# A change to a kernel

A Trainium2 kernel in raw Bass. Each change is traced through the code before it is run; then its result is given, and at the end why.

## The inputs

The reference program's inputs, by name, type and shape:

~~~text
L0_attn_x: float32 [2, 2048, 256]
L0_attn_ln1_w: float32 [256]
L0_attn_ln1_b: float32 [256]
L0_attn_ln2_w: float32 [256]
L0_attn_ln2_b: float32 [256]
L0_attn_in_proj_w: float32 [1024, 256]
L0_attn_conv_w: float32 [512, 1, 4]
L0_attn_conv_b: float32 [512]
L0_attn_x_proj_w: float32 [160, 512]
L0_attn_dt_proj_w: float32 [512, 128]
L0_attn_dt_proj_b: float32 [512]
L0_attn_A_log: float32 [512, 16]
L0_attn_D_skip: float32 [512]
L0_attn_out_proj_w: float32 [256, 512]
L0_attn_ff_proj_w: float32 [1024, 256]
L0_attn_ff_out_w: float32 [256, 512]
L0_ffn_router_w: float32 [256, 8]
L0_ffn_Wa: float32 [8, 256, 128]
L0_ffn_Wb: float32 [8, 128, 256]
~~~

## The kernel

This version passes the check below. Parts that the changes do not touch are left out, as marked.

~~~python
import math
from contextlib import ExitStack
import concourse.bass as bass
from concourse import mybir
B, L, DM, DI, S, TAPS, DTR, HID = 2, 2048, 256, 512, 16, 4, 128, 1024
NE, RANK = 8, 128
P = 128
T = 256
SUB = T // P
KM = DM // P
NJ = DI // P
NC = L // T
G = 4
NG = S // G
# ... lines 15 to 21 stand in the diff
BANKS_BX = 3
F1 = HID // 2 // P
# ... lines 24 to 36 stand in the diff
LINKS_BACK = 2
LINKS_TAIL = 10
def count(per_step, step, k):
    c, b = step
    value = c * (2 * per_step) + (per_step * b + k)
    return max(value, 0) if isinstance(value, int) else value
def is_first(step):
    return isinstance(step[0], int) and step == (0, 0)
def is_last(step):
    return isinstance(step[0], int) and step == (NC - 1, B - 1)
# ... lines 47 to 52 left out
def bx_bank(fill):
    return fill % BANKS_BX
def bx_before(fill):
    return fill - BANKS_BX if fill >= BANKS_BX else (30, 31, 29)[fill] - FILLS
# ... lines 57 to 83 stand in the diff
        iteration((c - 1, 0), (c - 1, 1), (c, 0), (c, 1), (c + 1, 0))
        iteration((c - 1, 1), (c, 0), (c, 1), (c + 1, 0), (c + 1, 1))
    iteration(None, None, None, None, (0, 0))
    iteration(None, None, None, (0, 0), (0, 1))
    iteration(None, None, (0, 0), (0, 1), (1, 0))
    iteration(None, (0, 0), (0, 1), (1, 0), (1, 1))
    pair(1)
    with eng.Fori(2, NC - 2) as c:
        pair(c)
    pair(NC - 2)
    iteration((NC - 2, 0), (NC - 2, 1), (NC - 1, 0), (NC - 1, 1), None)
    iteration((NC - 2, 1), (NC - 1, 0), (NC - 1, 1), None, None)
    iteration((NC - 1, 0), (NC - 1, 1), None, None, None)
    iteration((NC - 1, 1), None, None, None, None)
def mamba_moe(nc, x, params, w_in, w_x, w_dt, w_out, w_ff, w_fo, w_a, w_b, w_r, bc_scratch, cw_scratch, out):
# ... lines 99 to 105 left out
    with ctx:
        def sb(name, shape):
            return ctx.enter_context(nc.sbuf_tensor(name, shape, f32))
        def sem(name):
            return ctx.enter_context(nc.semaphore(name))
        par = sb("par", [P, NPAR])
        w_in_sb = sb("w_in_sb", [P, KM, 2 * DI])
        w_x_sb = sb("w_x_sb", [P, NJ, DTR + 2 * S])
# ... lines 114 to 120 left out
        ident = sb("ident", [P, P])
# ... lines 122 to 131 left out
        uT = sb("uT", [P, B, KM, T])
# ... lines 133 to 135 left out
        xc = sb("xc", [P, B, NJ, T])
# ... lines 137 to 142 left out
        low = sb("low", [P, T])
        bc = sb("bc", [2 * S, T])
# ... lines 145 to 147 left out
        BT = sb("BT", [P, B, SUB, S])
        uTs = sb("uTs", [P, B, SUB, DI])
        sz = sb("sz", [P, B, SUB, DI])
        bxT = sb("bxT", [P, RX, SUB, DI])
        bC = sb("bC", [P, RINGG, G, T])
        dA = sb("dA", [P, RA, NJ, T])
        h = sb("h", [P, 3, NJ, T])
        hC = sb("hC", [P, RC, NJ, T])
        state = sb("state", [P, B, NJ, S])
# ... lines 157 to 159 left out
        x1 = sb("x1", [P, SUB, DM])
# ... lines 161 to 184 left out
        psx = [ctx.enter_context(nc.psum_tensor(f"psx{i}", [P, PAIR, T], f32)) for i in range(BANKS_BX)]
        psy = [ctx.enter_context(nc.psum_tensor(f"psy{i}", [P, DI], f32)) for i in range(SUB)]
        psf = ctx.enter_context(nc.psum_tensor("psf", [P, 2, T], f32))
        psb = ctx.enter_context(nc.psum_tensor("psb", [P, 2, T], f32))
        pst = ctx.enter_context(nc.psum_tensor("pst", [P, 2, T], f32))
        loaded = {k: sem(f"loaded_{k}") for k in ("par", "in", "x", "dt", "out", "ff", "fo", "a", "b", "r")}
# ... lines 191 to 194 left out
        filled_in, filled_dt, filled_back, filled_tail = (sem("filled_in"), sem("filled_dt"), sem("filled_back"),
                                                          sem("filled_tail"))
        xf_loaded, xb_loaded, xk_copied = sem("xf_loaded"), sem("xb_loaded"), sem("xk_copied")
        stats = [sem(f"stats{k}") for k in range(3)]
        lnv_done = [sem(f"lnv_done{k}") for k in range(4)]
        rstd_done = [sem(f"rstd_done{k}") for k in range(4)]
        xn_done, un_done, uT_done = sem("xn_done"), sem("un_done"), sem("uT_done")
        halo_kept, edge_made, edge_summed, edge_added = (sem("halo_kept"), sem("edge_made"), sem("edge_summed"),
                                                         sem("edge_added"))
        tap0_done, conv_tap, xc_done = sem("tap0_done"), sem("conv_tap"), sem("xc_done")
        low_done, bc_done, bc_stored = sem("low_done"), sem("bc_done"), sem("bc_stored")
# ... lines 206 to 212 stand in the diff
        yg_done, yg_moved = sem("yg_done"), sem("yg_moved")
        x1_done, x1x_done, vn_done, vT_done = sem("x1_done"), sem("x1x_done"), sem("vn_done"), sem("vT_done")
        gate_done, hg_done = sem("gate_done"), sem("hg_done")
        x2_done, xe_done, eT_done = sem("x2_done"), sem("xe_done"), sem("eT_done")
        nrm_done, lnn_done, rn_done = sem("nrm_done"), sem("lnn_done"), sem("rn_done")
        lg_done, lgm_done, pr_done = sem("lg_done"), sem("lgm_done"), sem("pr_done")
        cw_done, cT_done, cw_stored, cbc_loaded = sem("cw_done"), sem("cT_done"), sem("cw_stored"), sem("cbc_loaded")
        hE_done, fin_done, out_stored = sem("hE_done"), sem("fin_done"), sem("out_stored")
# ... lines 221 to 224 left out
        def in_fill(name, m):
            return count(len(IN_UNITS), m, IN_UNITS.index(name) + 1)
        def dt_fill(name, m):
            return count(len(DT_UNITS), m, DT_UNITS.index(name) + 1)
# ... lines 229 to 234 left out
        def _(sp):
            def flat(w):
                return w[:, :, :].rearrange("p k m -> p (k m)") if len(w.shape) == 3 else w[:, :]
            def value(v):
                if not isinstance(v, int):
                    sp.compute_val(v)
                return v
            def load_x(m):
                copied = value(count(1, m, 0))
# ... lines 244 to 247 left out
            for key, dst, src in (("in", w_in_sb, w_in), ("x", w_x_sb, w_x), ("dt", w_dt_sb, w_dt)):
                sp.dma_start(flat(dst), src).then_inc(loaded[key], 16)
            late = [("out", w_out_sb, w_out), ("ff", w_ff_sb, w_ff), ("fo", w_fo_sb, w_fo), ("r", w_r_sb, w_r),
                    ("a", w_a_sb, w_a), ("b", w_b_sb, w_b)]
            def load_c(m, g, multiplied):
                sp.wait_ge(hc_done, multiplied)
                sp.dma_start(bC[:, g % RINGG], bc_scratch[m[1]][g * G:(g + 1) * G, :].partition_broadcast(P)
                             ).then_inc(c_loaded[g % RINGG], 16)
# ... lines 256 to 271 stand in the diff
                    sp.wait_ge(xn_done, made)
                    sp.dma_start(xk[:, m[1]], xn[:, m[1]]).then_inc(xk_copied, 16)
                if s == 13:
                    stored = value(count(16, m, 16))
                    multiplied = value(count(S, m, G * (1 - RINGG)))
                    sp.wait_ge(bc_stored, stored)
                    load_c(m, 0, multiplied)
            def main(s, n, part):
                if part == 0 and s in (0, 4, 8):
                    load_c(n, 1 + s // 4, value(count(S, n, G * (2 + s // 4 - RINGG))))
            def back(s, m):
                if s == 1:
                    added = value(count(1, m, 0))
# ... lines 285 to 291 stand in the diff
                    sp.wait_ge(cT_done, made)
                    sp.dma_start(cw_scratch, cT[:, :]).then_inc(cw_stored, 16)
                    sp.wait_ge(cw_stored, stored)
                    sp.wait_ge(filled_tail, weighed)
                    sp.dma_start(cbc[:, :, :], cw_scratch.partition_broadcast(P)).then_inc(cbc_loaded, 16)
                if s == 15:
                    sp.wait_ge(loaded["par"], 16)
# ... lines 299 to 305 stand in the diff
            nc.gpsimd.memset(ident[:, :], 0.0).then_inc(ident_zero, 1)
            pool.wait_ge(ident_zero, 1)
            nc.gpsimd.affine_select(out=ident[:, :], in_=ident[:, :], compare_op=ALU.not_equal, fill=1.0,
# ... lines 309 to 316 left out
            def value(v):
                if not isinstance(v, int):
                    pool.compute_val(v)
                return v
# ... lines 321 to 325 left out
            def enter(s, m):
                b = m[1]
                if s == 2:
# ... lines 329 to 336 left out
                    copied = value(count(16, m, -16))
# ... lines 338 to 344 left out
                if s == 3:
# ... lines 346 to 355 left out
                    for k in range(1, TAPS - 1):
                        n = TAPS - 1 - k
# ... lines 358 to 364 stand in the diff
            def ready(s, m):
                b = m[1]
                if s == 8:
                    pool.wait_ge(sp_fix, count(1, m, 1))
                    nc.gpsimd.tensor_tensor(sp_l[:, :, :], sp_l[:, :, :], sp_e[:, :, :], ALU.subtract
                                            ).then_inc(sp_rest, 1)
                if s == 9:
                    pool.wait_ge(relu_done, count(2, m, 2))
                    pool.wait_ge(sp_rest, count(1, m, 1))
                    nc.gpsimd.tensor_tensor(dt[:, b], dt[:, b], sp_l[:, :, :], ALU.add).then_inc(dt_done, 1)
                if s == 10:
                    pool.wait_ge(dt_done, count(1, m, 1))
                    pool.wait_ge(xc_done, count(1, m, 1))
                    nc.gpsimd.tensor_tensor(u[:, :, :], dt[:, b], xc[:, b], ALU.mult).then_inc(u_done, 1)
            def weigh_u(s, n):
# ... lines 380 to 399 stand in the diff
                if s == 7:
                    weighed, scaled = value(count(1, m, 0)), value(count(1, m, 1))
                    pool.wait_ge(ident_ready, 1)
                    pool.wait_ge(cw_done, weighed)
                    pool.wait_ge(rstd_done[2], scaled)
                    normalise(1, nx, x1, vn_done)
                if s == 11:
                    pool.wait_ge(xb_loaded, count(16, m, 16))
                    pool.wait_ge(x1_done, count(1, m, 1))
                    nc.gpsimd.tensor_tensor(xb[:, :, :], x1[:, :, :], xb[:, :, :], ALU.add).then_inc(x1x_done, 1)
                if s == 15:
                    turned, scaled = value(back_fill("vT", m)), value(count(1, m, 1))
                    pool.wait_ge(ident_ready, 1)
# ... lines 413 to 428 stand in the diff
                nc.scalar.activation(lnv[k][:, :], var, ACT.Ln, bias=eps_c[:, :]).then_inc(lnv_done[k], 1)
                act.wait_ge(lnv_done[k], count(1, m, 1))
                return nc.scalar.activation(rstd[k][:, :], lnv[k][:, :], ACT.Exp, scale=-0.5)
            def enter(s, m):
# ... lines 433 to 448 left out
                if s in (4, 5):
                    i = s - 4
                    act.wait_ge(skip_added, count(1, m, -1))
                    act.wait_ge(filled_in, in_fill(f"x{i}", m))
# ... lines 453 to 457 left out
                    if is_first(m):
                        act.wait_ge(halo_zero, 1)
# ... lines 460 to 477 stand in the diff
                    act.wait_ge(filled_dt, dt_fill(f"dt{i}", m))
                    for k in range(2):
                        j = 2 * i + k
                        nc.scalar.activation(sp_e[:, j, :], psf[:, k, :], ACT.Abs, bias=pcol(C_DTB + j))
                        last = nc.scalar.activation(dt[:, b, j, :], psf[:, k, :], ACT.Relu, bias=pcol(C_DTB + j))
                    last.then_inc(relu_done, 1)
                if s == 5:
# ... lines 485 to 506 stand in the diff
                if s in (13, 14):
                    j = s - 13
                    act.wait_ge(bxT_pool, count(len(POOL_STATES), m, -len(POOL_STATES)))
                    act.wait_ge(bxT_act, count(S - len(POOL_STATES), m, len(POOL_STATES) - S))
# ... lines 511 to 526 stand in the diff
                if s == 0:
                    act.wait_ge(dt_done, count(1, n, 1))
                    if is_first(n):
                        act.wait_ge(a_ready, 1)
                act.wait_ge(scan_done, count(FILLS, n, HALVES * (s + 1 - RA)))
                for j in range(NJ):
                    last = nc.scalar.activation(dA[:, s % RA, j, :], dt[:, n[1], j, :], ACT.Exp,
                                                scale=neg_a[:, j, s:s + 1])
# ... lines 535 to 559 stand in the diff
                if s in (3, 4):
                    i = s - 3
                    act.wait_ge(filled_back, back_fill(f"YG{i}", m))
                    nc.scalar.activation(yg[:, 2 * i:2 * i + 2, :], (psb, pst)[i][:, :, :], ACT.Copy).then_inc(yg_moved, 1)
# ... lines 564 to 576 stand in the diff
                        use_log_exp()
                if s == 15:
# ... lines 579 to 585 stand in the diff
                    act.wait_ge(nrm_done, count(1, m, 1))
                    nc.scalar.activation(lnn[:, :], nrm[:, 2, :], ACT.Ln, scale=float(2 ** LIFT)).then_inc(lnn_done, 1)
                    act.wait_ge(lnn_done, count(1, m, 1))
                    nc.scalar.activation(rn[:, :], lnn[:, :], ACT.Exp, scale=-0.5, bias=lift_c[:, :]).then_inc(rn_done, 1)
                if s == 3:
                    act.wait_ge(lgm_done, count(1, m, 1))
                    nc.scalar.activation(pr[:, :, :], lgm[:, :, :], ACT.Exp).then_inc(pr_done, 1)
                if s == 5:
# ... lines 594 to 600 stand in the diff
            nc.vector.memset(lift_c[:, :], 0.5 * LIFT * math.log(2.0)).then_inc(consts_ready, 1)
            nc.vector.memset(one_c[:, :], 1.0).then_inc(consts_ready, 1)
            nc.vector.memset(eps2_c[:, :], EPS * EPS).then_inc(consts_ready, 1)
            dve.wait_ge(loaded["par"], 16)
            dve.wait_ge(ln_one_ready, 1)
            dve.wait_ge(a_exp, 1)
            nc.vector.tensor_scalar(neg_a[:, :, :], neg_a[:, :, :], -1.0, None, ALU.mult).then_inc(a_ready, 1)
# ... lines 608 to 625 left out
            def enter(s, m):
                if s == 0:
                    dve.wait_ge(un_done, count(1, m, 0))
                    dve.wait_ge(xf_loaded, count(16, m, 16))
                    norm_stats(0, xf, "in", m)
                if s == 5:
                    add_taps(0, (1, 2, 3), m)
                if s == 6:
                    add_taps(1, (1, 2), m)
                if s == 7:
                    add_taps(1, (3,), m)
            def add_taps(i, taps, m):
                if taps[0] == 1:
                    dve.wait_ge(halo_kept, count(2, m, i + 1))
                for tap in taps:
                    k = TAPS - 1 - tap
                    for j in (2 * i, 2 * i + 1):
# ... lines 643 to 646 left out
                        nc.vector.scalar_tensor_tensor(out=acc[:, j, tap:], in0=psf[:, j % 2, 0:T - tap],
                                                       scalar=pcol(C_CONVW + j * TAPS + k), in1=acc[:, j, tap:],
                                                       op0=ALU.mult, op1=ALU.add).then_inc(conv_tap, 1)
            def ready(s, m):
                if s == 8:
                    dve.wait_ge(sp_ln, count(1, m, 1))
                    nc.vector.scalar_tensor_tensor(out=sp_l[:, :, :], in0=sp_l[:, :, :], scalar=ln_one[:, :],
                                                   in1=sp_e[:, :, :], op0=ALU.subtract, op1=ALU.add)
# ... lines 655 to 674 stand in the diff
                    dve.wait_ge(y_summed, count(S, m, S))
                    dve.wait_ge(sz_done, count(1, m, 1))
                    for j in range(SUB):
                        nc.vector.tensor_tensor(ygt[:, j, :], psy[j][:, :], sz[:, b, j, :], ALU.mult).then_inc(yg_done, 1)
                if s == 6:
                    dve.wait_ge(filled_back, back_fill("op", m))
                    dve.wait_ge(xk_copied, count(16, m, 16))
                    nc.vector.tensor_tensor(x1[:, :, :], xk[:, b], psb[:, :, :], ALU.add).then_inc(x1_done, 1)
# ... lines 683 to 697 left out
            def tail(s, m):
# ... lines 699 to 701 left out
                    link("tail", m, nc.vector.scalar_tensor_tensor(out=nrm[:, 0, :], in0=mv[2][:, :, 1],
                                                                   scalar=float(DM), in1=rstd[3][:, :], op0=ALU.mult,
                                                                   op1=ALU.mult))
                    link("tail", m, nc.vector.tensor_tensor(nrm[:, 1, :], nrm[:, 0, :], rstd[3][:, :], ALU.mult))
# ... lines 706 to 718 left out
                if s == 3:
# ... lines 720 to 723 left out
                    link("tail", m, nc.vector.tensor_tensor(eq, p_j, p_e, ALU.is_equal))
                    if is_first(m):
                        dve.wait_ge(earlier_ready, 1)
                    link("tail", m, nc.vector.tensor_tensor(eq, eq,
                                                            earlier[:, :, :].unsqueeze(1).to_broadcast([P, SUB, NE, NE]),
# ... lines 729 to 735 stand in the diff
                    link("tail", m, nc.vector.reciprocal(rden[:, :], den[:, :]))
# ... lines 737 to 744 stand in the diff
                    nc.vector.tensor_tensor(cbc[:, 2 * i:2 * i + 2, :], cbc[:, 2 * i:2 * i + 2, :], pst[:, :, :],
                                            ALU.mult).then_inc(hE_done, 1)
# ... lines 747 to 753 stand in the diff
            pe.wait_ge(ident_ready, 1)
            def value(v):
                if not isinstance(v, int):
                    pe.compute_val(v)
                return v
# ... lines 759 to 775 left out
            def enter(s, m):
                b = m[1]
                if s == 3:
                    pe.wait_ge(relu_done, count(2, m, 0))
                    pe.wait_ge(un_done, count(1, m, 1))
                    transposes(psf, un).then_inc(filled_in, 1)
                if s == 4:
                    first(m, "in")
                    pe.wait_ge(uT_done, count(1, m, 1))
                    project(psf, w_in_sb, uT[:, b], KM, [0, P]).then_inc(filled_in, 1)
# ... lines 786 to 809 stand in the diff
                    if is_last(m):
# ... lines 811 to 829 stand in the diff
                    pe.wait_ge(uTs_done, count(2, m, 1))
                    turn_u(1).then_inc(filled_dt, 1)
# ... lines 832 to 834 left out
            def step_sizes(i):
                for k in range(2):
# ... lines 837 to 845 stand in the diff
                flat = psf[:, :, :].rearrange("p k t -> p (k t)")
                for i in range(NJ):
                    last = nc.tensor.transpose(flat[:, i * P:(i + 1) * P], u[:, i, j * P:(j + 1) * P], ident[:, :])
                return last
            def fill_bx(s, i, n):
                fill = HALVES * s + i
                if i == 0:
                    on_pool, made = bx_maker(s)
                    if on_pool:
                        pe.wait_ge(bxT_pool, count(len(POOL_STATES), n, made + 1))
                    else:
                        pe.wait_ge(bxT_act, count(S - len(POOL_STATES), n, made + 1))
                pe.wait_ge(scan_done, count(FILLS, n, bx_before(fill) + 1))
                for k in range(PAIR):
# ... lines 860 to 866 stand in the diff
                pe.wait_ge(yg_done, count(2, n, 0))
                for j in range(SUB):
                    for i in range(NJ):
                        last = mm(psy[j][:, i * P:(i + 1) * P], sk[:, i, j * P:(j + 1) * P], ident[:, :],
                                  is_transpose=True, start=i == 0, stop=False, skip_group_check=True)
                last.then_inc(skip_added, 1)
            def sum_states(s, n):
                pe.wait_ge(hc_done, count(S, n, s + 1))
                for j in range(SUB):
                    for i in range(NJ):
                        last = mm(psy[j][:, i * P:(i + 1) * P], hC[:, s % RC, i, j * P:(j + 1) * P], ident[:, :],
                                  is_transpose=True, start=False, stop=s == S - 1, skip_group_check=True)
                last.then_inc(y_summed, 1)
# ... lines 880 to 885 stand in the diff
                    if s >= 2:
                        sum_states(s - 2, n)
            def back(s, m):
                if s in (0, 1):
# ... lines 890 to 895 stand in the diff
                    turn_y(1, pst).then_inc(filled_back, 1)
                if s == 4:
                    first(m, "out")
                    pe.wait_ge(yg_moved, count(2, m, 2))
# ... lines 900 to 917 stand in the diff
                    pe.wait_ge(hg_done, count(2, m, 1))
                    project(psb, w_ff_sb, nT, KM, [2 * P, 3 * P]).then_inc(filled_back, 1)
# ... lines 920 to 923 left out
                if s == 13:
                    project_tokens(psb, hg, w_fo_sb, F1, 1).then_inc(filled_back, 1)
# ... lines 926 to 931 left out
            def tail(s, m):
                if s == 0:
                    pe.wait_ge(xe_done, count(1, m, 1))
                    transposes(psb, nx).then_inc(filled_tail, 1)
                if s == 1:
                    first(m, "r")
                    pe.wait_ge(fin_done, count(1, m, 0))
                    pe.wait_ge(eT_done, count(1, m, 1))
                    for j in range(SUB):
                        for k in range(KM):
# ... lines 942 to 956 stand in the diff
                    else:
# ... lines 958 to 963 left out
                if s == 13:
# ... lines 965 to 971 stand in the diff
    from concourse.bass_utils import run_bass_kernel_spmd
# ... lines 973 to 1007 left out
~~~

## The check

Each version is built for the chip and then run in the instruction-level simulator with its race detector on. The run must end, and the outputs must be finite and agree with the reference within bounds. A version can fail by a data race, a semaphore race, a deadlock, NaN or inf, wrong values, a read of memory that it has not written, or a refusal by the build. The simulator fills memory that was never written with NaN and refuses most reads of bytes that still belong to an earlier tile. The race detector takes semaphore waits and drains, with what follows from them, as order. Queue order serves between TensorE's matmuls and transposes, except in the row-tile case below; on another engine it does not order a compute instruction's write after an earlier compute instruction's read, whatever the distance. It also counts as data races, when nothing orders them, two engines on one PSUM bank and 32-partition quadrant, reads included; two matmuls from different row tiles of one tiling mode into one bank and quadrant; and two Pool instructions in which different Q7 cores both read or both write the same 16 partitions, the cores being counted from each operand's start partition. A wait on an engine's compute instruction covers its earlier compute instructions. Most reads of SBUF or PSUM bytes last written under another tensor's name are refused, padding included.

## Change 1, to the kernel above

~~~diff
--- before.py
+++ after.py
@@ -15,7 +15,7 @@
 RINGG = 2
 RA = 4
 RC = 4
-RX = 2
+RX = 3
 HALVES = 2
 PAIR = NJ // HALVES
 FILLS = S * HALVES
@@ -24,13 +24,13 @@
 EPS = 1e-5
 NORM_FLOOR = 1e-12
 LIFT = 20
-POOL_STATES = (3, 8, 11, 14)
+POOL_STATES = (4, 6, 14, 15)
 C_CONVW, C_CONVB, C_DTB, C_DSKIP, C_ALOG = 0, NJ * TAPS, NJ * TAPS + NJ, NJ * TAPS + 2 * NJ, NJ * TAPS + 3 * NJ
 C_LN1W = C_ALOG + NJ * S
 C_LN1B, C_LN2W, C_LN2B = C_LN1W + KM, C_LN1W + 2 * KM, C_LN1W + 3 * KM
 NPAR = C_LN1W + 4 * KM
-IN_UNITS = ["uT", "x0", "x1", "low"]
-DT_UNITS = ["dt0", "dt1", "z0", "BT", "z1", "UT0", "UT1"]
+IN_UNITS = ["uT", "x0", "x1", "bc", "low"]
+DT_UNITS = ["dt0", "dt1", "z1", "BT", "UT0", "UT1"]
 BACK_UNITS = ["YG0", "YG1", "op", "vT", "G0", "G1", "A0", "A1", "fo"]
 TAIL_UNITS = ["xeT", "rt", "cT", "wa0", "wa1", "wa2", "wa3", "wb"]
 LINKS_IN = 1
@@ -57,27 +57,24 @@
 def bx_maker(s):
     on_pool = s in POOL_STATES
     return on_pool, sum((k in POOL_STATES) == on_pool for k in range(s))
-def h_slot(s):
+def made_at(s):
+    return s - 3 if s < S - 1 else S - 3
+def ring(s):
     return s % 3 if s < S - 1 else 1
-def h_before(s):
+def ring_before(s):
     if s == S - 1:
         return S - 3
     return s - 3 if s >= 3 else (12, 15, 14)[s] - S
-def drive(eng, enter, ready, main, back, tail, back_first=False):
+def drive(eng, order, enter, ready, main, back, tail):
     def iteration(t, k, n, r, e):
+        stages = {"enter": (enter, e), "ready": (ready, r), "back": (back, k), "tail": (tail, t)}
         for s in range(S):
             if n:
                 main(s, n, 0)
-            if t:
-                tail(s, t)
-            if k and back_first:
-                back(s, k)
-            if r:
-                ready(s, r)
-            if e:
-                enter(s, e)
-            if k and not back_first:
-                back(s, k)
+            for name in order:
+                stage, step = stages[name]
+                if step:
+                    stage(s, step)
             if n:
                 main(s, n, 1)
     def pair(c):
@@ -206,7 +203,8 @@
         c_loaded = [sem(f"c_loaded{i}") for i in range(RINGG)]
         relu_done, sp_exp, sp_ln = sem("relu_done"), sem("sp_exp"), sem("sp_ln")
         sp_fix, sp_rest, dt_done, u_done = sem("sp_fix"), sem("sp_rest"), sem("dt_done"), sem("u_done")
-        BT_done, uTs_done, z_copied, sz_done = sem("BT_done"), sem("uTs_done"), sem("z_copied"), sem("sz_done")
+        BT_done, uTs_done, z1_copied, sz_done = sem("BT_done"), sem("uTs_done"), sem("z1_copied"), sem("sz_done")
+        z0_filled, z0_copied = sem("z0_filled"), sem("z0_copied")
         bxT_pool, bxT_act, bx_filled = sem("bxT_pool"), sem("bxT_act"), sem("bx_filled")
         exp_done, scan_done, state_saved = sem("exp_done"), sem("scan_done"), sem("state_saved")
         hc_done, skip_added, y_summed = sem("hc_done"), sem("skip_added"), sem("y_summed")
@@ -256,16 +254,16 @@
             def enter(s, m):
                 if s == 4 and not is_last(m):
                     load_x(following(m))
-                if s == 15 and is_first(m):
-                    for key, dst, src in late:
-                        sp.dma_start(flat(dst), src).then_inc(loaded[key], 16)
-            def ready(s, m):
-                if s == 2:
+                if s == 13:
                     spread, made = value(count(16 * NG // RINGG, m, -16 * NG // RINGG)), value(count(1, m, 1))
                     for i in range(RINGG):
                         sp.wait_ge(c_loaded[i], spread)
                     sp.wait_ge(bc_done, made)
                     sp.dma_start(bc_scratch[m[1]], bc[S:2 * S, :]).then_inc(bc_stored, 16)
+                if s == 15 and is_first(m):
+                    for key, dst, src in late:
+                        sp.dma_start(flat(dst), src).then_inc(loaded[key], 16)
+            def ready(s, m):
                 if s == 8:
                     gone, made = value(count(1, m, -1)), value(count(1, m, 1))
                     sp.wait_ge(x1_done, gone)
@@ -285,7 +283,7 @@
                     sp.wait_ge(x2_done, added)
                     sp.dma_start(xb[:, :, :], x_v[m[0], m[1]]).then_inc(xb_loaded, 16)
             def tail(s, m):
-                if s == 6:
+                if s == 5:
                     spread, made = value(count(16, m, 0)), value(count(1, m, 1))
                     stored, weighed = value(count(16, m, 16)), value(count(len(TAIL_UNITS), m, 0))
                     sp.wait_ge(cbc_loaded, spread)
@@ -299,7 +297,7 @@
                     done = value(count(1, m, 1))
                     sp.wait_ge(fin_done, done)
                     sp.dma_start(out_v[m[0], m[1]], x2[:, m[1]]).then_inc(out_stored, 16)
-            drive(sp, enter, ready, main, back, tail)
+            drive(sp, ("tail", "back", "ready", "enter"), enter, ready, main, back, tail)
             sp.wait_ge(out_stored, 16 * B * NC)
         @block.gpsimd
         def _(pool):
@@ -358,7 +356,7 @@
                         nc.gpsimd.tensor_tensor(edge[:, 0, :, 0:n], edge[:, 0, :, 0:n], edge[:, k, :, 0:n], ALU.add
                                                 ).then_inc(edge_summed, 1)
                         pool.wait_ge(edge_summed, count(TAPS - 2, m, k))
-                if s == 8:
+                if s == 9:
                     pool.wait_ge(conv_tap, count(NJ * (TAPS - 1), m, NJ * (TAPS - 1)))
                     nc.gpsimd.tensor_tensor(acc[:, :, 0:TAPS - 1], acc[:, :, 0:TAPS - 1], edge[:, 0], ALU.add
                                             ).then_inc(edge_added, 1)
@@ -380,20 +378,22 @@
                 if s == POOL_STATES[0]:
                     pool.wait_ge(BT_done, count(1, n, 1))
                     pool.wait_ge(uTs_done, count(2, n, 2))
-                pool.wait_ge(bx_filled, count(FILLS, n, HALVES * (s - RX + 1)))
-                nc.gpsimd.tensor_tensor(bxT[:, s % RX], uTs[:, n[1]],
+                pool.wait_ge(bx_filled, count(FILLS, n, HALVES * (ring_before(s) + 1)))
+                nc.gpsimd.tensor_tensor(bxT[:, ring(s)], uTs[:, n[1]],
                                         BT[:, n[1], :, s:s + 1].to_broadcast([P, SUB, DI]), ALU.mult
                                         ).then_inc(bxT_pool, 1)
             def main(s, n, part):
-                if part == 0 and s + 2 in POOL_STATES:
-                    weigh_u(s + 2, n)
+                if part == 0:
+                    for k in POOL_STATES:
+                        if made_at(k) == s:
+                            weigh_u(k, n)
                 if part == 1:
                     g = s // G
                     pool.wait_ge(scan_done, count(FILLS, n, HALVES * (s + 1)))
                     if s % G == 0:
                         pool.wait_ge(c_loaded[g % RINGG], count(16 * NG // RINGG, n, 16 * (g // RINGG + 1)))
                     pool.wait_ge(y_summed, count(S, n, s + 1 - RC))
-                    nc.gpsimd.tensor_tensor(hC[:, s % RC], h[:, h_slot(s)],
+                    nc.gpsimd.tensor_tensor(hC[:, s % RC], h[:, ring(s)],
                                             bC[:, g % RINGG, s % G:s % G + 1, :].to_broadcast([P, NJ, T]),
                                             ALU.mult).then_inc(hc_done, 1)
             def back(s, m):
@@ -413,16 +413,15 @@
                     pool.wait_ge(filled_back, turned)
                     pool.wait_ge(rstd_done[3], scaled)
                     normalise(2, nx, x2[:, m[1]], xe_done)
-            drive(pool, enter, ready, main, back, lambda s, m: None)
+            drive(pool, ("back", "ready", "enter"), enter, ready, main, back, lambda s, m: None)
         @block.scalar
         def _(act):
             def use_log_exp():
                 nc.scalar.preload_act_table_set("natural_log_exp_and_others")
             act.wait_ge(loaded["par"], 16)
             act.wait_ge(consts_ready, 4)
-            nc.scalar.preload_act_table_set("natural_log")
+            use_log_exp()
             nc.scalar.activation(ln_one[:, :], one_c[:, :], ACT.Ln).then_inc(ln_one_ready, 1)
-            use_log_exp()
             nc.scalar.activation(neg_a[:, :, :], par[:, C_ALOG:C_ALOG + NJ * S].rearrange("p (j s) -> p j s", s=S),
                                  ACT.Exp).then_inc(a_exp, 1)
             def inv_std(k, var, m):
@@ -460,18 +459,20 @@
                     act.wait_ge(edge_made, count(1, m, 1))
                     nc.scalar.activation(halo[:, b, 2 * i:2 * i + 2], psf[:, :, T - TAPS + 1:T], ACT.Copy
                                          ).then_inc(halo_kept, 1)
-                if s == 9:
+                if s == 10:
                     act.wait_ge(edge_added, count(1, m, 1))
                     nc.scalar.activation(xc[:, b, :, :], acc[:, :, :], ACT.Silu).then_inc(xc_done, 1)
                     if isinstance(m[0], int) and m[0] == 0:
                         use_log_exp()
+                if s == 12:
+                    act.wait_ge(bc_stored, count(16, m, 0))
+                    act.wait_ge(filled_in, in_fill("bc", m))
+                    nc.scalar.activation(bc[:, :], psf[0:2 * S, 1, :], ACT.Copy).then_inc(bc_done, 1)
             def ready(s, m):
                 b = m[1]
                 if s == 0:
                     act.wait_ge(filled_in, in_fill("low", m))
                     nc.scalar.activation(low[:, :], psf[:, 0, :], ACT.Copy).then_inc(low_done, 1)
-                    act.wait_ge(bc_stored, count(16, m, 0))
-                    nc.scalar.activation(bc[:, :], psf[0:2 * S, 1, :], ACT.Copy).then_inc(bc_done, 1)
                 if s in (1, 2):
                     i = s - 1
                     act.wait_ge(sp_rest, count(1, m, 0))
@@ -485,22 +486,20 @@
                     act.wait_ge(relu_done, count(2, m, 2))
                     nc.scalar.activation(sp_e[:, :, :], sp_e[:, :, :], ACT.Exp, scale=-1.0).then_inc(sp_exp, 1)
                 if s == 6:
-                    nc.scalar.preload_act_table_set("natural_log")
                     act.wait_ge(sp_exp, count(1, m, 1))
                     act.wait_ge(filled_dt, count(len(DT_UNITS), m, 0))
                     nc.scalar.activation(sp_l[:, :, :], sp_e[:, :, :], ACT.Ln, bias=one_c[:, :]).then_inc(sp_ln, 1)
-                    use_log_exp()
-                if s == 10:
+                if s == 9:
                     act.wait_ge(filled_dt, dt_fill("BT", m))
                     nc.scalar.activation(BT[:, b], psf[:, 0, 0:SUB * S].rearrange("p (j s) -> p j s", s=S), ACT.Copy
                                          ).then_inc(BT_done, 1)
-                if s in (8, 11):
-                    j = 0 if s == 8 else 1
+                if s == 8:
                     act.wait_ge(yg_done, count(2, m, -2))
-                    act.wait_ge(filled_dt, dt_fill(f"z{j}", m))
-                    nc.scalar.activation(sz[:, b, j, :], psf[:, :, :].rearrange("p k t -> p (k t)"), ACT.Copy
-                                         ).then_inc(z_copied, 1)
+                    act.wait_ge(filled_dt, dt_fill("z1", m))
+                    nc.scalar.activation(sz[:, b, 1, :], psf[:, :, :].rearrange("p k t -> p (k t)"), ACT.Copy
+                                         ).then_inc(z1_copied, 1)
                 if s == 12:
+                    act.wait_ge(xc_done, count(1, m, 1 if is_last(m) else 2))
                     for j in range(NJ):
                         last = nc.scalar.activation(sk[:, j, :], xc[:, b, j, :], ACT.Copy, scale=pcol(C_DSKIP + j))
                     last.then_inc(skip_ready, 1)
@@ -511,16 +510,21 @@
                     act.wait_ge(filled_dt, dt_fill(f"UT{j}", m))
                     nc.scalar.activation(uTs[:, b, j, :], psf[:, :, :].rearrange("p k t -> p (k t)"), ACT.Copy
                                          ).then_inc(uTs_done, 1)
-                if s in (14, 15):
-                    weigh_u(s - 14, m)
-                    decay(s - 14, m)
+                if s >= 13:
+                    made(s - S, m)
+            def made(turn, n):
+                for k in range(S):
+                    if made_at(k) == turn and k not in POOL_STATES:
+                        weigh_u(k, n)
+                if turn + 3 < S:
+                    decay(turn + 3, n)
             def weigh_u(s, n):
                 if s == 0:
                     act.wait_ge(BT_done, count(1, n, 1))
                     act.wait_ge(uTs_done, count(2, n, 2))
-                act.wait_ge(bx_filled, count(FILLS, n, HALVES * (s - RX + 1)))
+                act.wait_ge(bx_filled, count(FILLS, n, HALVES * (ring_before(s) + 1)))
                 for j in range(SUB):
-                    last = nc.scalar.activation(bxT[:, s % RX, j, :], uTs[:, n[1], j, :], ACT.Copy,
+                    last = nc.scalar.activation(bxT[:, ring(s), j, :], uTs[:, n[1], j, :], ACT.Copy,
                                                 scale=BT[:, n[1], j, s:s + 1])
                 last.then_inc(bxT_act, 1)
             def decay(s, n):
@@ -535,25 +539,28 @@
                 last.then_inc(exp_done, 1)
             def keep_state(s, n):
                 act.wait_ge(scan_done, count(FILLS, n, HALVES * (s + 1)))
-                nc.scalar.activation(state[:, n[1], :, s:s + 1], h[:, h_slot(s), :, T - 1:T], ACT.Copy
+                nc.scalar.activation(state[:, n[1], :, s:s + 1], h[:, ring(s), :, T - 1:T], ACT.Copy
                                      ).then_inc(state_saved, 1)
             def gate(i, m):
                 act.wait_ge(filled_back, back_fill(f"G{i}", m))
                 nc.scalar.activation(hg[:, 2 * i:2 * i + 2, :], psb[:, :, :], ACT.Silu).then_inc(gate_done, 1)
             def main(s, n, part):
+                if part == 0 and s == 3:
+                    act.wait_ge(yg_done, count(2, n, -2))
+                    act.wait_ge(z0_filled, count(1, n, 1))
+                    nc.scalar.activation(sz[:, n[1], 0, :], psb[:, :, :].rearrange("p k t -> p (k t)"), ACT.Copy
+                                         ).then_inc(z0_copied, 1)
                 if part == 1:
                     if s > 0:
                         keep_state(s - 1, n)
-                    if s == 9:
-                        act.wait_ge(z_copied, count(2, n, 2))
+                    if s == 10:
+                        act.wait_ge(z0_copied, count(1, n, 1))
+                        act.wait_ge(z1_copied, count(1, n, 1))
                         nc.scalar.activation(sz[:, n[1]], sz[:, n[1]], ACT.Silu).then_inc(sz_done, 1)
                         if not is_first(n):
                             gate(1, prev(n))
                         use_log_exp()
-                    if s + 2 < S:
-                        if s + 2 not in POOL_STATES:
-                            weigh_u(s + 2, n)
-                        decay(s + 2, n)
+                    made(s, n)
             def back(s, m):
                 if s == 0:
                     keep_state(S - 1, m)
@@ -564,13 +571,13 @@
                 if s == 7:
                     act.wait_ge(stats[1], count(1, m, 1))
                     inv_std(2, mv[1][:, :, 1], m).then_inc(rstd_done[2], 1)
-                if s == 8:
+                if s == 9:
                     act.wait_ge(filled_back, back_fill("vT", m))
                     for k in range(KM):
                         last = nc.scalar.activation(nT[:, k, :], psb[:, k, :], ACT.Identity, scale=pcol(C_LN2W + k),
                                                     bias=pcol(C_LN2B + k))
                     last.then_inc(vT_done, 1)
-                if s == 9:
+                if s == 10:
                     gate(0, m)
                     if is_last(m):
                         gate(1, m)
@@ -579,7 +586,7 @@
                     act.wait_ge(stats[2], count(1, m, 1))
                     inv_std(3, mv[2][:, :, 1], m).then_inc(rstd_done[3], 1)
             def tail(s, m):
-                if s == 0:
+                if s == 1:
                     act.wait_ge(filled_tail, tail_fill("xeT", m))
                     nc.scalar.activation(eT[:, :, :], psb[:, :, :], ACT.Copy).then_inc(eT_done, 1)
                 if s == 1:
@@ -594,7 +601,7 @@
                     act.wait_ge(filled_tail, tail_fill("cT", m))
                     act.wait_ge(cw_stored, count(16, m, 0))
                     nc.scalar.activation(cT[:, :], pst[0:NE, 0, :], ACT.Copy).then_inc(cT_done, 1)
-            drive(act, enter, ready, main, back, tail)
+            drive(act, ("tail", "back", "ready", "enter"), enter, ready, main, back, tail)
         @block.vector
         def _(dve):
             nc.vector.memset(eps_c[:, :], EPS).then_inc(consts_ready, 1)
@@ -655,20 +662,18 @@
                     nc.vector.tensor_scalar(sp_e[:, :, :], sp_e[:, :, :], 1.0, -1.0, ALU.add, ALU.add
                                             ).then_inc(sp_fix, 1)
             def main(s, n, part):
-                b, r = n[1], h_slot(s)
-                if part == 1:
+                b, r = n[1], ring(s)
+                if part == 0:
                     dve.wait_ge(exp_done, count(S, n, s + 1))
-                    dve.wait_ge(hc_done, count(S, n, h_before(s) + 1))
-                    dve.wait_ge(state_saved, count(S, n, h_before(s) + 1))
-                    for i in range(HALVES):
-                        fill = HALVES * s + i
-                        dve.wait_ge(bx_filled, count(FILLS, n, fill + 1))
-                        for k in range(PAIR):
-                            j = PAIR * i + k
-                            last = nc.vector.tensor_tensor_scan(h[:, r, j, :], dA[:, s % RA, j, :],
-                                                                psx[bx_bank(fill)][:, k, :], state[:, b, j, s:s + 1],
-                                                                ALU.mult, ALU.add)
-                        last.then_inc(scan_done, 1)
+                    dve.wait_ge(hc_done, count(S, n, ring_before(s) + 1))
+                    dve.wait_ge(state_saved, count(S, n, ring_before(s) + 1))
+                fill = HALVES * s + part
+                dve.wait_ge(bx_filled, count(FILLS, n, fill + 1))
+                for k in range(PAIR):
+                    j = PAIR * part + k
+                    last = nc.vector.tensor_tensor_scan(h[:, r, j, :], dA[:, s % RA, j, :], psx[bx_bank(fill)][:, k, :],
+                                                        state[:, b, j, s:s + 1], ALU.mult, ALU.add)
+                last.then_inc(scan_done, 1)
             def back(s, m):
                 b = m[1]
                 if s == 2:
@@ -729,7 +734,6 @@
                                                             ALU.mult))
                     link("tail", m, nc.vector.tensor_tensor(gt, gt, eq, ALU.add))
                     link("tail", m, nc.vector.reduce_sum(rank[:, :, :], gt, X))
-                if s == 4:
                     link("tail", m, nc.vector.scalar_tensor_tensor(out=psel[:, :, :], in0=rank[:, :, :], scalar=1.5,
                                                                    in1=pr[:, :, :], op0=ALU.is_lt, op1=ALU.mult))
                     link("tail", m, nc.vector.reduce_sum(den[:, :], psel[:, :, :], X))
@@ -737,8 +741,8 @@
                     dve.wait_ge(filled_tail, count(len(TAIL_UNITS), m, 0))
                     nc.vector.tensor_tensor(cw[:, :, :], psel[:, :, :], rden[:, :].unsqueeze(2).to_broadcast([P, SUB, NE]),
                                             ALU.mult).then_inc(cw_done, 1)
-                if s in (8, 9, 10, 11):
-                    i = s - 8
+                if s in (7, 8, 9, 10):
+                    i = s - 7
                     dve.wait_ge(filled_tail, tail_fill(f"wa{i}", m))
                     if i == 0:
                         dve.wait_ge(cbc_loaded, count(16, m, 16))
@@ -747,7 +751,7 @@
                 if s == 15:
                     dve.wait_ge(filled_tail, tail_fill("wb", m))
                     nc.vector.tensor_tensor(x2[:, b], x2[:, b], pst[:, :, :], ALU.add).then_inc(fin_done, 1)
-            drive(dve, enter, ready, main, back, tail, back_first=True)
+            drive(dve, ("back", "tail", "ready", "enter"), enter, ready, main, back, tail)
         @block.tensor
         def _(pe):
             mm = nc.tensor.matmul
@@ -786,24 +790,27 @@
                 if s == 5:
                     pe.wait_ge(conv_tap, count(NJ * (TAPS - 1), m, NJ // 2 * (TAPS - 1)))
                     project(psf, w_in_sb, uT[:, b], KM, [2 * P, 3 * P]).then_inc(filled_in, 1)
-                if s == 15:
+                if s == 11:
                     first(m, "x")
-                    pe.wait_ge(uTs_done, count(2, m, 0))
+                    pe.wait_ge(BT_done, count(1, m, 0))
                     pe.wait_ge(xc_done, count(1, m, 1))
-                    for k in range(NJ):
-                        mm(psf[:, 0, :], w_x_sb[:, k, 0:DTR], xc[:, b, k, :], start=k == 0, stop=k == NJ - 1)
                     for k in range(NJ):
                         last = mm(psf[0:2 * S, 1, :], w_x_sb[:, k, DTR:DTR + 2 * S], xc[:, b, k, :],
                                   start=k == 0, stop=k == NJ - 1)
                     last.then_inc(filled_in, 1)
+                if s == 15:
+                    pe.wait_ge(bc_done, count(1, m, 1))
+                    pe.wait_ge(uTs_done, count(2, m, 0))
+                    for k in range(NJ):
+                        last = mm(psf[:, 0, :], w_x_sb[:, k, 0:DTR], xc[:, b, k, :], start=k == 0, stop=k == NJ - 1)
+                    last.then_inc(filled_in, 1)
             def ready(s, m):
                 b = m[1]
-                if s == 1:
+                if s == 0:
                     first(m, "dt")
                     pe.wait_ge(low_done, count(1, m, 1))
-                    pe.wait_ge(bc_done, count(1, m, 1))
                     step_sizes(0).then_inc(filled_dt, 1)
-                if s == 2:
+                if s == 1:
                     pe.wait_ge(relu_done, count(2, m, 1))
                     step_sizes(1).then_inc(filled_dt, 1)
                 if s == 7:
@@ -811,19 +818,18 @@
                         pe.wait_ge(relu_done, count(2, m, 2))
                     else:
                         pe.wait_ge(conv_tap, count(NJ * (TAPS - 1), m, 2 * NJ * (TAPS - 1)))
-                    gate_inputs(0, b).then_inc(filled_dt, 1)
+                    gate_inputs(psf, 1, b).then_inc(filled_dt, 1)
                 if s == 9:
-                    copied = value(count(2, m, 1))
+                    copied = value(count(1, m, 1))
                     pe.wait_ge(ident_ready, 1)
-                    pe.wait_ge(z_copied, copied)
+                    pe.wait_ge(z1_copied, copied)
                     for j in range(SUB):
                         last = nc.tensor.transpose(psf[:, 0, j * S:(j + 1) * S], bc[0:S, j * P:(j + 1) * P], ident[0:S, 0:S])
                     last.then_inc(filled_dt, 1)
-                if s == 11:
+                if s == 12:
                     pe.wait_ge(BT_done, count(1, m, 1))
-                    gate_inputs(1, b).then_inc(filled_dt, 1)
-                if s == 12:
-                    pe.wait_ge(z_copied, count(2, m, 2))
+                    if not is_last(m):
+                        pe.wait_ge(bc_done, count(1, m, 2))
                     pe.wait_ge(u_done, count(1, m, 1))
                     turn_u(0).then_inc(filled_dt, 1)
                 if s == 13:
@@ -837,9 +843,9 @@
                     j = 2 * i + k
                     last = mm(psf[:, k, :], w_dt_sb[:, j * P:(j + 1) * P], low[:, :], start=True, stop=True)
                 return last
-            def gate_inputs(j, b):
+            def gate_inputs(dst, j, b):
                 for k in range(KM):
-                    last = mm(psf[:, :, :].rearrange("p k t -> p (k t)"), uT[:, b, k, j * P:(j + 1) * P],
+                    last = mm(dst[:, :, :].rearrange("p k t -> p (k t)"), uT[:, b, k, j * P:(j + 1) * P],
                               w_in_sb[:, k, DI:2 * DI], start=k == 0, stop=k == KM - 1)
                 return last
             def turn_u(j):
@@ -860,7 +866,7 @@
                     c = (PAIR * i + k) * P
                     for j in range(SUB):
                         last = nc.tensor.transpose(psx[bx_bank(fill)][:, k, j * P:(j + 1) * P],
-                                                   bxT[:, s % RX, j, c:c + P], ident[:, :])
+                                                   bxT[:, ring(s), j, c:c + P], ident[:, :])
                 last.then_inc(bx_filled, 1)
             def add_skip(n):
                 pe.wait_ge(skip_ready, count(1, n, 1))
@@ -880,6 +886,9 @@
             def main(s, n, part):
                 if s + 1 < S:
                     fill_bx(s + 1, part, n)
+                if part == 0 and s == 2:
+                    pe.wait_ge(eT_done, count(1, n, -1))
+                    gate_inputs(psb, 0, n[1]).then_inc(z0_filled, 1)
                 if part == 1:
                     if s == 2:
                         add_skip(n)
@@ -890,6 +899,8 @@
                     sum_states(S - 2 + s, m)
                 if s == 3:
                     pe.wait_ge(eT_done, count(1, m, 0))
+                    if not is_last(m):
+                        pe.wait_ge(z0_copied, count(1, m, 2))
                     pe.wait_ge(yg_done, count(2, m, 2))
                     turn_y(0, psb).then_inc(filled_back, 1)
                     pe.wait_ge(lg_done, count(1, m, 0))
@@ -900,18 +911,17 @@
                     project_tokens(psb, yg, w_out_sb, NJ, 0)
                 if s == 5:
                     project_tokens(psb, yg, w_out_sb, NJ, 1).then_inc(filled_back, 1)
-                if s == 7:
+                if s == 8:
                     pe.wait_ge(x1_done, count(1, m, 1))
                     pe.wait_ge(vn_done, count(1, m, 1))
                     transposes(psb, nx).then_inc(filled_back, 1)
-                if s == 8:
+                if s == 9:
                     first(m, "ff")
                     pe.wait_ge(vT_done, count(1, m, 1))
                     project(psb, w_ff_sb, nT, KM, [HID // 2, HID // 2 + P]).then_inc(filled_back, 1)
-                if s == 9:
+                if s == 10:
                     pe.wait_ge(gate_done, count(2, m, 1))
                     project(psb, w_ff_sb, nT, KM, [HID // 2 + 2 * P, HID // 2 + 3 * P]).then_inc(filled_back, 1)
-                if s == 10:
                     pe.wait_ge(gate_done, count(2, m, 2))
                     project(psb, w_ff_sb, nT, KM, [0, P]).then_inc(filled_back, 1)
                 if s == 11:
@@ -942,15 +952,15 @@
                             last = mm(pst[:, 0, j * NE:(j + 1) * NE], eT[:, k, j * P:(j + 1) * P], w_r_sb[:, k, :],
                                       start=k == 0, stop=k == KM - 1)
                     last.then_inc(filled_tail, 1)
-                if s == 5:
+                if s == 4:
                     if not is_last(m):
                         pe.wait_ge(yg_moved, count(2, m, 4))
                     pe.wait_ge(cw_done, count(1, m, 1))
                     for j in range(SUB):
                         last = nc.tensor.transpose(pst[0:NE, 0, j * P:(j + 1) * P], cw[:, j, :], ident[:, :])
                     last.then_inc(filled_tail, 1)
-                if s in (6, 8, 9, 10):
-                    i = 0 if s == 6 else s - 7
+                if s in (6, 7, 8, 9):
+                    i = s - 6
                     first(m, "a")
                     if i == 0:
                         pe.wait_ge(cT_done, count(1, m, 1))
@@ -965,7 +975,7 @@
                     project_tokens(pst, cbc, w_b_sb, NE, 0, range(NE // 2, NE))
                 if s == 14:
                     project_tokens(pst, cbc, w_b_sb, NE, 1).then_inc(filled_tail, 1)
-            drive(pe, enter, ready, main, back, tail)
+            drive(pe, ("ready", "enter", "back", "tail"), enter, ready, main, back, tail)
 def kernel(**inputs):
     import numpy as np
     import concourse.bacc as bacc
~~~

### Trace

1. Hunks in order.
- Constants: `RX = 3`, `POOL_STATES = (4, 6, 14, 15)`, and unit lists with "bc" before "low" and no "z0".
- Helpers: `made_at`, `ring` and `ring_before`; `drive` takes an order of stages.
- Semaphores: `z_copied` becomes `z1_copied`; `z0_filled` and `z0_copied` are new.
- SP: the bc store moves to enter 13 and the cw store to tail 5.
- Pool: edge add at enter 9, `weigh_u` placed by `made_at`, bxT and h slots by `ring`.
- ScalarE: one table set at the start, xc at enter 10, bc copy at enter 12, BT at ready 9, z1 at ready 8, an xc_done wait at ready 12, `made(s - S, m)` at ready 13 to 15, z0 from psb at main 3, sz Silu at main 10, vT, gate and eT moved.
- VectorE: scans split over the two parts, tail merged and moved.
- TensorE: bc at enter 11, low at enter 15, dt at ready 0 and 1, z1 at 7, UT0 at 12, z0 into psb at main 2, back and tail moved.

2. Ring arithmetic. bxT has slots 0, 1 and 2. `ring` gives 0,1,2,0,... up to state 14 in slot 2, then state 15 in slot 1. The last user of slot 1 before 15 is 13, and `ring_before(15)` is S - 3 = 13. For the next step, slot 0 was last used by 12, slot 1 by 15 and slot 2 by 14, which matches `(12, 15, 14)[s] - S`. The indices hold, and `h` with 3 slots uses the same map.

3. Who makes each state? `made_at` gives -3, -2, -1 for states 0, 1, 2, then 0 for state 3, up to 11 for 14, and 13 for 15. Pool makes 4 at main 1, 6 at main 3, 14 at main 11 and 15 at main 13. ScalarE takes the others in increasing order. `bx_maker` counts earlier states of the same class, so state 6 is the second Pool product and PE waits for bxT_pool 2. The counts agree.

4. psf hand-over in the first iterations. At enter 11 of (0,0) PE waits for `xc_done` 1, set by ScalarE at enter 10, and writes psf[0:32, 1]. ScalarE copies it to bc at enter 12 after `in_fill("bc")` = 4, then bc_done = 1. At enter 15 PE waits for `bc_done` 1 and writes low into psf, giving filled_in 5. SP at enter 13 waits bc_done 1 and stores, so bc_stored reaches 16. This stretch closes for (0,0).

5. Second iteration, ready (0,0) with enter (0,1). ScalarE ready 0 copies low after filled_in 5. PE ready 0 waits low_done 1 and writes dt0; PE ready 1 waits relu_done 1 and writes dt1. PE enter 3 waits `relu_done` 2 and transposes un for (0,1). At ready 7 PE waits conv_tap 24, both halves of (0,1), then writes z1; ScalarE ready 8 copies it, z1_copied 1. PE ready 9 waits that and writes BT's block; ScalarE ready 9 gives BT_done 1. PE enter 11 waits `count(1, (0,1), 0)` = 1 for BT_done and xc_done 2. ScalarE's xc at enter 10 depends on edge_added 2, from Pool enter 9 after conv_tap 24. No cycle appears so far.

6. Turn 12. ScalarE ready 12 waits xc_done `count(1, (0,0), 2)` = 2, already issued at enter 10. ScalarE enter 12 waits bc_stored 16, given by the previous iteration's SP store, and filled_in 9 (bc of (0,1)), then bc_done 2. The old bc was read by PE's BT transpose, and ScalarE waited for that at ready 9, so the overwrite is ordered. PE ready 12 waits bc_done 2 and u_done 1, then writes UT0: filled_dt 5. That closes by ScalarE's enter 12 not needing PE's ready 12.

7. Turn 13 on ScalarE, m = (0,0). The branch `if s in (13, 14):` sets `j = s - 13` = 0, waits `filled_dt` for UT0, copies `uTs[:, b, 0, :]` and increments `uTs_done` to 1. The second copy, j = 1, belongs to s = 14.

8. Next in the same call: `if s >= 13: made(s - S, m)` gives `made(-3, (0,0))`. In `made`, k = 0 has `made_at(0) == 0 - 3 == -3` and is not a Pool state, so `weigh_u(0, (0,0))` runs. Does its wait already hold? It says `if s == 0: act.wait_ge(BT_done, count(1, n, 1))`, which is 1 and met, then `act.wait_ge(uTs_done, count(2, n, 2))`, which is 2. The semaphore stands at 1.

9. Can another engine supply the second increment? `then_inc(uTs_done, 1)` appears only on ScalarE's copy of psf into uTs; PE and Pool only wait on it. PE ready 13 does wait for uTs_done `count(2, m, 1)` = 1, so it writes UT1 and raises filled_dt to 6, but the copy that takes UT1 stands at ScalarE ready 14, behind the blocked wait. ScalarE's queue is strict FIFO, as the Trainium skill's page "TensorE: Matmul & The Clock Gate" says, and a wait ahead in its stream holds everything behind it. ScalarE therefore waits on its own later instruction. In the old code weigh_u(0) stood at s = 14, after the j = 1 copy; the new lead of three turns puts it one turn too early.

10. Could the value be reached by an earlier surplus? uTs_done starts at 0, and for (0,0) `count` gives exactly 2 with no clamp. No earlier step exists, so no surplus. The failure is certain in the second iteration.

11. Does anything fail before it? The scan hunk has no trip yet, since n is None in the first two iterations, so the split scans, z0 in psb, back and tail changes are unreached. The table change leaves Ln and Exp in `natural_log_exp_and_others`, which has both. The xc Silu at enter 10 is followed by `use_log_exp()`. The reads of psf by ScalarE and VectorE that steps 4 to 6 trace are ordered by the waits named there. Lines 433 to 448, 453 to 457 and 832 to 834 are left out, and rest unjudged.

12. Remaining places, briefly. z0: PE main 2 waits `eT_done` `count(1, n, -1)`, ScalarE main 3 copies, and PE back 3 waits z0_copied for the next step. decay(0) waits for scans through the previous state 12, and slot 0 of dA was that state's. These are plausible and later than the blocked wait.

13. Weighing. The one certain fault is ScalarE at ready 13 of (0,0): it waits for uTs_done 2 while the second increment lies behind it on the same queue. PE then waits for bxT_act 1 before state 0 can be filled, and every engine stops. No race, space excess or illegal operand is found ahead of it. The forecast is a deadlock.

Verdict before the run: it deadlocks (chance of passing: 3 in 100).

### Result

The version deadlocked.

~~~text
DeadlockException: Deadlock detected!
simulate(): machine quiescent with 5 timeline(s) still parked — deadlock:
  Core 0: ACT waits for an instruction of its own.
  The program has branches, so an instruction said to be still to come may never run.
  Core 0: ACT is stuck at I-1803 (EventSemaphore, just before kernel.py:527): uTs_done (Sem162) is 1 and must be >= 2. ACT I-1816 (Activation, kernel.py:511) would add 1, but comes 9 instructions after this wait, on the same engine; 18 more instructions would add to it.
  Core 0: PE is stuck at I-7514 (EventSemaphore, just before kernel.py:868): bxT_act (Sem168) is 0 and must be >= 1. ACT I-1805 (Activation, kernel.py:527) would add 1, but comes 2 instructions after I-1803, where ACT is stuck; 119 more instructions would add to it.
  Core 0: DVE is stuck at I-4549 (EventSemaphore, just before kernel.py:674): exp_done (Sem170) is 0 and must be >= 1. ACT I-1812 (Activation, kernel.py:537) would add 1, but comes 7 instructions after I-1803, where ACT is stuck; 159 more instructions would add to it.
  Core 0: PL is stuck at I-510 (EventSemaphore, just before kernel.py:396): scan_done (Sem171) is 0 and must be >= 2. DVE I-4552 (TensorScalarPtr, kernel.py:674) would add 1, but comes 3 instructions after I-4549, where DVE is stuck; 319 more instructions would add to it.
  Core 0: SP is stuck at I-85 (DMACopy, kernel.py:252): hc_done (Sem173) is 0 and must be >= 4. PL I-511 (TensorTensor, kernel.py:396) would add 1, but comes 1 instruction after I-510, where PL is stuck; 159 more instructions would add to it.
~~~

## Trying a fix

Steps 8 and 9 found it: at kernel.py:527 ACT wants uTs_done 2 while it is 1, and its own I-1816 at kernel.py:511 comes nine instructions later. State 0's product has to follow the second uTs copy, so `made_at` may give no turn before -2.

~~~diff
--- before.py
+++ after.py
@@ -59,5 +59,5 @@
     return on_pool, sum((k in POOL_STATES) == on_pool for k in range(s))
 def made_at(s):
-    return s - 3 if s < S - 1 else S - 3
+    return max(s - 3, -2) if s < S - 1 else S - 3
 def ring(s):
     return s % 3 if s < S - 1 else 1
~~~

State 0 is now weighed at ready 14, after the j = 1 copy and before state 1, so bxT_act keeps its order; no Pool state moves, and decay(0) stays at 13. State 1 there still waits for all 32 fills of the step before, the last of which PE issues in main 14 part 1. That closes if PE's left-out fill of state 0 stands at ready 15, as is likely. Moves in back and tail, not yet run, are the remaining risk. Chance of passing: 75 in 100.

The patched version passed the check.

The patched version passed, which bears out the cause and the forecast for state 0. It was not run on a chip. The patch cures the fault: product 0 now follows both uTs copies. It gives up one turn of lead for state 0 only; `decay(0, n)` keeps turn 13. The printed code shows no other place to mend. The fill at ready 15 was a guess at left-out lines, and the pass does not locate it. No hunk was tested alone.

## Why change 1 failed

An engine cannot pass a wait whose missing increment follows in its own stream; the message gives this rule ("ACT waits for an instruction of its own"). Before the change, `weigh_u(s - 14, m)` ran from turn 14, after the UT1 copy, so both increments preceded the wait. The first scan needs `decay(0, n)`, which also stands behind that wait, so the stop spreads. A chip would hang as well (not run).

The trace in hindsight. The trace's forecast was right. Steps 7 to 9 decided it and hold. Steps 4 to 6 used hand-overs whose neighbouring lines are partly left out; the first run shows that ScalarE got through to turn 13. Step 12's doubts about z0 and the dA slots were not settled by that run, since the stop came before any scan. The patched version ran through them and passed, so they hid no second fault that the check finds. Step 11 left lines 433 to 448, 453 to 457 and 832 to 834 unjudged; the patch left them as they were.

To carry over. When a change makes work some turns earlier on an engine, recount each wait of the moved call. The counted increments that this engine itself makes must stand before the wait in its stream, and those of other engines must not depend on anything behind the wait.
